# First hand-synchronised version of the field-pair projection: resident weights, double-buffered batch tiles, PSUM halves by field parity, and staged stores

A Trainium2 kernel in raw Bass, reviewed for correctness before it was run.

## The reference

~~~python
import numpy as np
import jax
import jax.numpy as jnp
def _softmax(x, axis=-1):
    return jax.nn.softmax(x, axis=axis)
def _gelu(x):
    return jax.nn.gelu(x, approximate=True)
def _silu(x):
    return jax.nn.silu(x)
def _sigmoid(x):
    return jax.nn.sigmoid(x)
def _layernorm(x, axis=-1, eps=1e-05):
    m = jnp.mean(x, axis=axis, keepdims=True)
    v = jnp.var(x, axis=axis, keepdims=True)
    return (x - m) / jnp.sqrt(v + eps)
def _scatter_add(tgt, idx, src, axis=0):
    return tgt.at[idx].add(src)
def _segment_sum(src, seg, n):
    return jax.ops.segment_sum(src, seg, n)
kernel_name = 'mk_rec_standalone_d1_rec_r8_19b5a3'
def setup_inputs(seed: int=0):
    np.random.seed(seed)
    _w = jnp.asarray
    def _rec_inputs():
        import jax
        import jax.numpy as jnp
        _rk = jax.random.key(seed)
        r_x = 7.22013e-05 + 1.00017 * jax.random.normal(jax.random.fold_in(_rk, 1), (2048, 32, 64), jnp.float32)
        return r_x
    r_x = _rec_inputs()
    def _L0_rec_setup():
        import jax, jax.numpy as jnp
        import numpy as np
        from itertools import combinations
        NUM_FIELDS = 32
        INPUT_DIM = 64
        BATCH = 512
        PAIRS = np.array(list(combinations(range(NUM_FIELDS), 2)), dtype=np.int32)
        key = jax.random.key(seed)
        k1, k2 = jax.random.split(key)
        x = jax.random.normal(k1, (BATCH, NUM_FIELDS, INPUT_DIM), dtype=jnp.float32)
        W = jax.random.normal(k2, (PAIRS.shape[0], INPUT_DIM, INPUT_DIM), dtype=jnp.float32) * 0.05
        return {'x': x, 'W': W}
    _L0_rec_all = _L0_rec_setup()
    _L0_rec_in = {k: v for k, v in _L0_rec_all.items() if k in ('W',)}
    del _L0_rec_all
    return {'r_x': r_x, 'L0_rec_W': _L0_rec_in['W']}
def reference(r_x, L0_rec_W):
    import jax
    import jax.numpy as jnp
    def _L0_rec_ref(x, W):
        import jax, jax.numpy as jnp
        import numpy as np
        from itertools import combinations
        NUM_FIELDS = 32
        INPUT_DIM = 64
        BATCH = 512
        PAIRS = np.array(list(combinations(range(NUM_FIELDS), 2)), dtype=np.int32)
        pi = jnp.asarray(PAIRS[:, 0])
        pj = jnp.asarray(PAIRS[:, 1])
        xi = x[:, pi, :]
        xj = x[:, pj, :]
        proj = jnp.einsum('bpd,pod->bpo', xi, W)
        return proj * xj
    y = _L0_rec_ref(r_x, L0_rec_W)
    return y
_drawn_inputs = setup_inputs
def setup_inputs(seed=0):
    import zlib
    import numpy as np
    out = dict(_drawn_inputs(seed))
    spreads = {}
    factors = {}
    for name, (base, spread) in spreads.items():
        noise = np.random.default_rng([zlib.crc32(name.encode()), seed]).standard_normal(out[name].shape)
        drawn = base * np.exp(spread * noise) if base else spread * noise
        out[name] = jnp.asarray(drawn.astype(out[name].dtype))
    for name, factor in factors.items():
        out[name] = (out[name] * factor).astype(out[name].dtype)
    return out
~~~

## The kernel

A first version; none has passed the check yet.

For every pair of fields (i, j) the kernel projects field i through that pair's 64×64 matrix and multiplies the result by field j. Weights stay in SBUF for the whole run, with even fields on partitions 0–63 and odd fields on 64–127, so two 64-row matmuls can share the PE array. Batch tiles of 128 rows are processed two per loop trip in two input buffers, which the Activation queue refills once their previous contents are used. VectorE multiplies straight out of PSUM into five rotating staging slots, and the Sync queue stores each group as one contiguous run of output columns.

~~~python
from contextlib import ExitStack
import concourse.bass as bass
from concourse import mybir
F32 = mybir.dt.float32
ALU = mybir.AluOpType
P = 128
BANK = 512
HALF_BUF = 2 * BANK
PSUM_BUFS = 2
SLOTS = 5
def pair_index(i, j, fields):
    return i * (2 * fields - i - 1) // 2 + (j - i - 1)
def plan(fields, dim):
    fit = HALF_BUF // dim
    m_groups = [[m] for m in range(8)] + [[8, 9], [10, 11, 12, 13, 14, 15]]
    groups = []
    for ms in m_groups:
        steps = []
        held = None
        for m in ms:
            i = 2 * m
            length = fields - 1 - i
            n_steps = -(-length // fit)
            if n_steps == 1 and held is not None and held + length <= fit:
                held += length
                steps[-1][0].append((i, i + 1, length))
                if length > 1:
                    steps[-1][1].append((i + 1, i + 2, length - 1))
                continue
            done = [0, 0]
            for s in range(n_steps):
                segs = []
                for h in range(2):
                    total = length - h
                    upto = -(-total * (s + 1) // n_steps)
                    segs.append([(i + h, i + h + 1 + done[h], upto - done[h])])
                    done[h] = upto
                steps.append(segs)
            held = length if n_steps == 1 else None
        first = pair_index(2 * ms[0], 2 * ms[0] + 1, fields)
        last_m = ms[-1]
        end = pair_index(2 * last_m + 2, 2 * last_m + 3, fields) if 2 * last_m + 3 < fields \
            else fields * (fields - 1) // 2
        groups.append((ms, steps, first, end))
    return groups
def w_column(i, fields):
    return sum(fields - 1 - 2 * m for m in range(i // 2))
def field_pair_project(nc, x, xt, wt, out, fields, dim):
    batch = x.shape[0]
    tiles = batch // P
    groups = plan(fields, dim)
    n_groups = len(groups)
    steps_per_tile = sum(len(g[1]) for g in groups)
    loops = tiles // 2
    uses_per_loop = 2 * steps_per_tile // PSUM_BUFS
    slot_uses_per_loop = 2 * n_groups // SLOTS
    slot_pairs = max(end - first for _, _, first, end in groups)
    assert n_groups % SLOTS == 0 and tiles % 2 == 0
    with ExitStack() as ctx:
        def sb(name, shape):
            return ctx.enter_context(nc.sbuf_tensor(name, shape, F32))
        def sem(name):
            return ctx.enter_context(nc.semaphore(name))
        w_sb = sb("w_sb", [P, wt.shape[1]])
        x_sb = [sb(f"x_sb{h}", [P, fields * dim]) for h in range(2)]
        xt_sb = [sb(f"xt_sb{h}", [P, fields // 2, P]) for h in range(2)]
        staged = [sb(f"staged{s}", [P, slot_pairs * dim]) for s in range(SLOTS)]
        proj = [[ctx.enter_context(nc.psum_tensor(f"proj{b}_{h}", [P, HALF_BUF], F32)) for h in range(2)]
                for b in range(PSUM_BUFS)]
        w_loaded = [sem(f"w_loaded{g}") for g in range(n_groups)]
        x_loaded = [sem(f"x_loaded{h}") for h in range(2)]
        xt_loaded = [sem(f"xt_loaded{h}") for h in range(2)]
        x_used = [sem(f"x_used{h}") for h in range(2)]
        xt_used = [sem(f"xt_used{h}") for h in range(2)]
        projected = [[sem(f"projected{b}_{h}") for h in range(2)] for b in range(PSUM_BUFS)]
        scaled = [[sem(f"scaled{b}_{h}") for h in range(2)] for b in range(PSUM_BUFS)]
        stored = [sem(f"stored{s}") for s in range(SLOTS)]
        block = ctx.enter_context(nc.Block())
        @block.scalar
        def _(act):
            w_edges = [w_column(2 * g[0][0], fields) * dim for g in groups] + [wt.shape[1]]
            act.dma_start(xt_sb[0][:], xt[0]).then_inc(xt_loaded[0], 16)
            for g in range(n_groups):
                act.dma_start(w_sb[:, w_edges[g]:w_edges[g + 1]],
                              wt[:, w_edges[g]:w_edges[g + 1]]).then_inc(w_loaded[g], 16)
                if g == 0:
                    act.dma_start(x_sb[0][:], x[0:P, :]).then_inc(x_loaded[0], 16)
            act.dma_start(xt_sb[1][:], xt[1]).then_inc(xt_loaded[1], 16)
            act.dma_start(x_sb[1][:], x[P:2 * P, :]).then_inc(x_loaded[1], 16)
            with act.Fori(1, loops) as t:
                for h in range(2):
                    act.wait_ge(xt_used[h], t)
                    act.dma_start(xt_sb[h][:], xt[bass.ds(2 * t + h, 1), :, :, :].rearrange("a p m b -> p (a m) b")
                                  ).then_inc(xt_loaded[h], 16)
                    act.wait_ge(x_used[h], t)
                    act.dma_start(x_sb[h][:], x[bass.ds((2 * t + h) * P, P), :]).then_inc(x_loaded[h], 16)
        @block.tensor
        def _(pe):
            with pe.Fori(0, loops) as t:
                count = 0
                for h in range(2):
                    pe.wait_ge(xt_loaded[h], 16 * t + 16)
                    for g, (_, steps, _, _) in enumerate(groups):
                        if h == 0:
                            pe.wait_ge(w_loaded[g], 16)
                        for k, step in enumerate(steps):
                            buf, use = count % PSUM_BUFS, count // PSUM_BUFS
                            work = [[], []]
                            for half, segs in enumerate(step):
                                at = 0
                                for i, j0, n in segs:
                                    col = (w_column(i, fields) + j0 - i - 1) * dim
                                    left = n * dim
                                    while left:
                                        w = min(left, BANK - at % BANK)
                                        work[half].append((i, at, col, w))
                                        at, col, left = at + w, col + w, left - w
                            for half in range(2):
                                pe.wait_ge(scaled[buf][half], uses_per_loop * t + use)
                            for n in range(max(len(work[0]), len(work[1]))):
                                for half in range(2):
                                    if n >= len(work[half]):
                                        continue
                                    i, at, col, w = work[half][n]
                                    rows = slice(half * dim, (half + 1) * dim)
                                    mm = nc.tensor.matmul(proj[buf][half][:, at:at + w],
                                                          xt_sb[h][rows, i // 2, :], w_sb[rows, col:col + w],
                                                          start=True, stop=True)
                                    if n == len(work[half]) - 1:
                                        mm.then_inc(projected[buf][half], 1)
                            count += 1
        @block.vector
        def _(dve):
            with dve.Fori(0, loops) as t:
                count = 0
                slot_use = 0
                for h in range(2):
                    dve.wait_ge(x_loaded[h], 16 * t + 16)
                    for g, (_, steps, first, _) in enumerate(groups):
                        slot, slot_use = (h * n_groups + g) % SLOTS, (h * n_groups + g) // SLOTS
                        dve.wait_ge(stored[slot], 16 * slot_uses_per_loop * t + 16 * slot_use)
                        for k, step in enumerate(steps):
                            buf, use = count % PSUM_BUFS, count // PSUM_BUFS
                            for half, segs in enumerate(step):
                                dve.wait_ge(projected[buf][half], uses_per_loop * t + use + 1)
                                at = 0
                                for i, j0, n in segs:
                                    to = (pair_index(i, j0, fields) - first) * dim
                                    mul = nc.vector.tensor_tensor(
                                        staged[slot][:, to:to + n * dim], proj[buf][half][:, at:at + n * dim],
                                        x_sb[h][:, j0 * dim:(j0 + n) * dim], ALU.mult)
                                    at += n * dim
                                mul.then_inc(scaled[buf][half], 1)
                            count += 1
        @block.sync
        def _(sp):
            with sp.Fori(0, loops) as t:
                count = 0
                for h in range(2):
                    for g, (_, steps, first, end) in enumerate(groups):
                        slot = (h * n_groups + g) % SLOTS
                        count += len(steps)
                        buf, use = (count - 1) % PSUM_BUFS, (count - 1) // PSUM_BUFS
                        for half in range(2):
                            sp.wait_ge(scaled[buf][half], uses_per_loop * t + use + 1)
                        sp.dma_start(out[bass.ds((2 * t + h) * P, P), first * dim:end * dim],
                                     staged[slot][:, 0:(end - first) * dim]).then_inc(stored[slot], 16)
            for s in range(SLOTS):
                sp.wait_ge(stored[s], 16 * slot_uses_per_loop * loops)
def kernel(r_x, L0_rec_W):
    import numpy as np
    import concourse.bacc as bacc
    from concourse.bass_utils import run_bass_kernel_spmd
    batch, fields, dim = r_x.shape
    pairs = L0_rec_W.shape[0]
    xt = np.ascontiguousarray(np.asarray(r_x).reshape(batch // P, P, fields // 2, 2, dim).transpose(0, 3, 4, 2, 1)
                              ).reshape(batch // P, P, fields // 2, P)
    by_pair = np.asarray(L0_rec_W).transpose(2, 0, 1)
    width = w_column(fields, fields)
    wt = np.zeros((2, dim, width, dim), by_pair.dtype)
    for i in range(fields - 1):
        n = fields - 1 - i
        p = pair_index(i, i + 1, fields)
        c = w_column(i, fields)
        wt[i % 2, :, c:c + n] = by_pair[:, p:p + n]
    arrays = {
        "x_dram": np.ascontiguousarray(r_x).reshape(batch, fields * dim),
        "xt_dram": xt,
        "wt_dram": wt.reshape(P, width * dim),
    }
    nc = bacc.Bacc("TRN2", target_bir_lowering=False, num_devices=1)
    aps = [nc.dram_tensor(n, a.shape, F32, kind="ExternalInput").ap() for n, a in arrays.items()]
    out = nc.dram_tensor("out_dram", (batch, pairs * dim), F32, kind="ExternalOutput").ap()
    field_pair_project(nc, *aps, out, fields, dim)
    r = run_bass_kernel_spmd(nc, [arrays], core_ids=[0])
    return r.results[0]["out_dram"].reshape(batch, pairs, dim)
~~~

## The check

The check is the build for the chip, then a run in the instruction-level simulator with its race detector on. The run must end, and the outputs must be finite and agree with the reference within bounds. The ways it can end:

A. it passes
B. a data race: two accesses to the same memory (SBUF, PSUM or DRAM) that nothing orders, a PSUM bank conflict among them
C. a semaphore race: a wait that different increments can meet, or an increment or clear that is not ordered with a wait and can change what the wait sees
D. deadlock or hang: instructions wait on each other for ever, whether the build finds the cycle, the simulator stops, or the run times out
E. NaN or inf turns up in an output or on the way
F. wrong values: finite, but they differ from the reference by more than the check allows
G. a read of memory that was never written or still holds another tile's data, or an access out of bounds
H. the build refuses the kernel: no space, an operand or instruction that the hardware rules do not allow, or a check of the builder such as low-precision accumulation
I. the chip stops the program with an error

## The review, before the run

The input refill handshake carries the most risk, so it comes first.

**Input buffers `xt_sb` and `x_sb`.** ACT writes them. PE reads `xt_sb` and DVE reads `x_sb`. The load direction is ordered by `pe.wait_ge(xt_loaded[h], 16 * t + 16)` and `dve.wait_ge(x_loaded[h], 16 * t + 16)`.

The release direction is `act.wait_ge(xt_used[h], t)` and `act.wait_ge(x_used[h], t)`, inside `act.Fori(1, loops)`. With 16 tiles, `loops` is 8, so the first values asked for are 1.

The kernel has three kinds of compute increment or store increment: `mm.then_inc(projected[buf][half], 1)`, `mul.then_inc(scaled[buf][half], 1)` and `.then_inc(stored[slot], 16)`. The remaining increments are the loads'. `xt_used` and `x_used` appear only where they are created and where ACT waits on them. Nothing increments either one.

Trip by trip:
- The prologue loads both halves once, so each `xt_loaded[h]` and `x_loaded[h]` stands at 16.
- Trip t=0 needs 16 and runs both tiles.
- At t=1 PE needs `xt_loaded[0]` ≥ 32 and DVE needs `x_loaded[0]` ≥ 32.
- The DMAs that would raise them sit behind ACT's wait for `xt_used[0]` ≥ 1, which stays at 0.
- SP finishes the stores of tiles 0 and 1, then waits for a `scaled` value of trip 1 that never comes.

All four queues stop. No missing order on these buffers can show as a race, because the second load never issues.

**Could something fail earlier, in trip 0 or in the build?**

- SBUF: weights 65,536 B, x and xt 32,768 B, five slots of 66·256 = 16,896 B. The total is 182,784 B per partition, which fits in the roughly 208 KiB that the Trainium skill's "SBUF — State Buffer" page gives.
- PSUM: four tensors of 4 KiB fill exactly eight banks. `min(left, BANK - at % BANK)` keeps each matmul inside one bank. The parity halves use different banks.
- `start=True` more than once in a bank clears bits, not data. No group accumulates, so packed segments survive.
- Plan: m=0..7 give 16 steps, [8,9] gives 2, [10..15] gives 3, so 21 per tile. Two tiles make 42 steps, 21 uses per buffer per trip, matching `uses_per_loop`. No half exceeds 16 pairs (1,024 columns) and none is empty.
- PE to DVE: `uses_per_loop * t + use + 1` on `projected` is exact. One increment per half and step is on the last piece, and matmuls complete in order.
- DVE to PE: PE waits for `scaled` at 21t+use on both halves before overwriting. Exact.
- Slots: 20 groups over 5 slots give 4 stores per slot and trip. DVE waits for 16·(4t+slot_use), so only one store per slot semaphore is in flight.
- SP waits for both halves of a group's last step. Earlier multiplies precede it on the same FIFO engine.
- Weights: one semaphore per group. Both parities share a column range that the group's DMA covers, and the unused odd column is a host zero.
- Layout: `transpose(0, 3, 4, 2, 1)` puts parity·64+d on rows. `transpose(2, 0, 1)` puts d on rows and o innermost. Each matmul contracts d for field i, and the DVE slice at `j0 * dim` supplies field j.
- Each multiply has one PSUM input and one SBUF input, both starting at partition 0. All data is fp32.
- Builder calls such as `Fori`, dynamic `bass.ds` and the size-one rearrange look ordinary. They leave a small chance of a refusal.

**Least trust:** the pair `act.wait_ge(xt_used[h], t)` and `act.wait_ge(x_used[h], t)`, which have no producer on any engine.

Chances: A 1%, B 2%, C 1%, D 91%, E 0%, F 1%, G 1%, H 3%, I 0%.

Forecast: D.

## The result

The version deadlocked.

~~~text
DeadlockException: Deadlock detected!
simulate(): machine quiescent with 5 timeline(s) still parked — deadlock:
  core 0 I-117: parked on SemWait { wait: SyncWait { sync_type: semaphore, id: 112, ant_name: Some("xt_loaded0"), wait_mode: sem_ge_reg, wait_value: None, wait_reg: Some("PE_tmp_114") }, receive_overhead_ns: 12 }
  core 0 I-435: parked on SemWait { wait: SyncWait { sync_type: semaphore, id: 110, ant_name: Some("x_loaded0"), wait_mode: sem_ge_reg, wait_value: None, wait_reg: Some("DVE_tmp_431") }, receive_overhead_ns: 11 }
  core 0 I-699: parked on SemWait { wait: SyncWait { sync_type: semaphore, id: 124, ant_name: Some("scaled1_0"), wait_mode: sem_ge_reg, wait_value: None, wait_reg: Some("SP_tmp_696") }, receive_overhead_ns: 0 }
  core 0 I-904: parked on SemWait { wait: SyncWait { sync_type: semaphore, id: 96, ant_name: Some("barrier_Pool_Activation_PE_DVE_SP_gather"), wait_mode: sem_ge_imm, wait_value: Some(4), wait_reg: None }, receive_overhead_ns: 8 }
  core 0 I-906: parked on SemWait { wait: SyncWait { sync_type: semaphore, id: 116, ant_name: Some("xt_used0"), wait_mode: sem_ge_reg, wait_value: None, wait_reg: Some("Activation_Activation___fori_66_i_snap_69") }, receive_overhead_ns: 4 }
  The program has branches, so an instruction said to be still to come may never run.
  Core 0: ACT is stuck at I-906 (FusedRegOps, just before kernel.py:93): xt_used0 (Sem116) is 0 and must be >= 1. Nothing found on this core adds to it.
  Core 0: PL is stuck at I-904 (EventSemaphore): barrier_Pool_Activation_PE_DVE_SP_gather (Sem96) is 0 and must be >= 4. ACT I-895 (Drain) would add 1, but comes 11 instructions after I-906, where ACT is stuck; 3 more instructions would add to it.
  Core 0: SP is stuck at I-699 (EventSemaphore, just before kernel.py:166): scaled1_0 (Sem124) is 21 and must be >= 22. DVE I-446 (TensorTensor, kernel.py:149) adds 1 on each pass of its loop, and DVE is stuck in that loop at I-435; 20 more instructions would add to it.
  Core 0: PE is stuck at I-117 (EventSemaphore, just before kernel.py:126): xt_loaded0 (Sem112) is 16 and must be >= 32. ACT I-78 (DMACopy, kernel.py:93) would add 16, but comes 1 instruction after I-906, where ACT is stuck.
  Core 0: DVE is stuck at I-435 (RegisterAlu, just before kernel.py:149): x_loaded0 (Sem110) is 16 and must be >= 32. ACT I-86 (DMACopy, kernel.py:96) would add 16, but comes 3 instructions after I-906, where ACT is stuck.
~~~

## The repair

A later version passed the same check. Against the failing version:

~~~diff
--- before.py
+++ after.py
@@ -70,8 +70,6 @@
         w_loaded = [sem(f"w_loaded{g}") for g in range(n_groups)]
         x_loaded = [sem(f"x_loaded{h}") for h in range(2)]
         xt_loaded = [sem(f"xt_loaded{h}") for h in range(2)]
-        x_used = [sem(f"x_used{h}") for h in range(2)]
-        xt_used = [sem(f"xt_used{h}") for h in range(2)]
         projected = [[sem(f"projected{b}_{h}") for h in range(2)] for b in range(PSUM_BUFS)]
         scaled = [[sem(f"scaled{b}_{h}") for h in range(2)] for b in range(PSUM_BUFS)]
         stored = [sem(f"stored{s}") for s in range(SLOTS)]
@@ -89,10 +87,14 @@
             act.dma_start(x_sb[1][:], x[P:2 * P, :]).then_inc(x_loaded[1], 16)
             with act.Fori(1, loops) as t:
                 for h in range(2):
-                    act.wait_ge(xt_used[h], t)
+                    last = (h + 1) * steps_per_tile - 1
+                    buf, use = last % PSUM_BUFS, last // PSUM_BUFS
+                    for half in range(2):
+                        act.wait_ge(projected[buf][half], uses_per_loop * (t - 1) + use + 1)
                     act.dma_start(xt_sb[h][:], xt[bass.ds(2 * t + h, 1), :, :, :].rearrange("a p m b -> p (a m) b")
                                   ).then_inc(xt_loaded[h], 16)
-                    act.wait_ge(x_used[h], t)
+                    for half in range(2):
+                        act.wait_ge(scaled[buf][half], uses_per_loop * (t - 1) + use + 1)
                     act.dma_start(x_sb[h][:], x[bass.ds((2 * t + h) * P, P), :]).then_inc(x_loaded[h], 16)
         @block.tensor
         def _(pe):
~~~

## Which parts matter

Each of these was run through the same check:

- only the part of the repair at lines 92 to 95 (from `act.wait_ge(xt_used[h], t)`) of the failing version: passed the check

## Why

The fault is two pairs of semaphores that are waited on and never raised. `xt_used` and `x_used` are created and then named only by ACT, in `act.wait_ge(xt_used[h], t)` and `act.wait_ge(x_used[h], t)`. No `.then_inc` on any engine names them. The tool says the same of the first: "Nothing found on this core adds to it."

The order of events follows from the trip counts. There are 16 tiles, so `loops` is 8. ACT's prologue loads both halves once, which puts `xt_loaded[h]` and `x_loaded[h]` at 16. PE and DVE run `Fori(0, loops)`, and their trip t=0 needs `16 * t + 16` = 16, so it completes for both halves.

ACT's loop is `act.Fori(1, loops)`, so its first wait asks for `xt_used[0]` ≥ 1. In code order that wait stands before the refill of `xt_sb[0]`, and that refill stands before the wait and refill for `x_sb[0]`. ACT therefore parks with both refills still ahead of it.

At t=1 PE waits for `xt_loaded[0]` ≥ 32 and DVE waits for `x_loaded[0]` ≥ 32. Both values stay at 16, as reported. PE and DVE wait for ACT, and ACT waits for an increment that does not exist. It is a missing producer rather than a closed cycle.

SP is a consequence. Each tile has 21 steps, so trip 0 has 42 and raises each `scaled` semaphore 21 times. In trip 1, group 0 has two steps, so SP waits on buffer 1, use 0, for 21·1 + 0 + 1 = 22. The message gives `scaled1_0` as 21 against 22. The Pool engine is parked at a barrier whose ACT contribution comes after ACT's stuck wait.

The repair replaces both waits with semaphores that already have producers. The last step of half h is number 20 or 41, which gives buffer 0 use 10, or buffer 1 use 20.
- The `xt_sb` refill waits for both halves of `projected` at 21·(t−1)+11 or 21·(t−1)+21. Those are the increments on the last matmuls that read the previous tile, and matmuls complete in program order.
- The `x_sb` refill waits for the same values of `scaled`, raised by the last multiplies that read `x_sb[h]`. Earlier multiplies precede them on the in-order VectorE queue.

This is a cure. Each refill is now ordered after the last read of the tile it replaces, and every value asked for is reached in PE's and DVE's trip t−1, whose loads are already issued.

The run of parts decides the rest. The change at lines 92 to 95, which holds both replaced waits, passed alone. Deleting the two declarations is tidying: that run passed with them still in place.

The two waits were not tried separately. By the code, replacing only the first would leave ACT stuck at `x_used[0]` (not run). Deleting both waits would end the hang but leave nothing to order the refills after the reads (not run). Raising `xt_used` and `x_used` once per tile, on completion of PE's and DVE's last read of that tile, would be another cure in principle (not run).

## On a chip

Yes, by the code: a wait for a value that no instruction produces cannot be met on a chip either, so the refills never issue and the run never finishes. The Trainium skill's "Debugging Trainium Hangs" page lists unsatisfiable semaphore waits as a cause of kernel hangs, which end in an execution timeout. No chip run is shown.

## The review in hindsight

The review was right, and its deciding step was listing every `then_inc` in the kernel and finding that "`xt_used` and `x_used` appear only where they are created and where ACT waits on them." It then walked the trips and predicted PE at `xt_loaded[0]` ≥ 32, DVE at `x_loaded[0]` ≥ 32 and ACT at `xt_used[0]` ≥ 1 with the value 0. All three match the report.

Its count of 21 uses per buffer and trip is borne out by `scaled1_0` standing at 21, and its statement that SP waits for a `scaled` value of trip 1 matches the 22 asked for. It also said why the missing order would not show as a race first: the second load never issues.

The report also shows a fifth parked timeline, the Pool engine at a barrier. That follows from the same stall and does not change the explanation.

## What to carry to other kernels

In hand-synchronised code, list each semaphore with its increments and its waits, and treat one that has waits but no increment as a hang at the first nonzero value asked for. A prologue that fills the buffers can let the first trip run cleanly, so count the second trip too, where the release of those buffers is first needed. Before adding a release semaphore, see whether an existing completion count already marks the last read: here `projected` and `scaled` did, and waiting on them passed the check.
